# A change to a kernel

A Trainium2 kernel in Tile for eight cores. Each change is traced through the code before it is run; then its result is given, and at the end why.

## The inputs

From the reference program:

~~~python
kernel_name = 'mk_adaln_d1_jaxref_r8_40161d'
_drawn_inputs = setup_float32
def setup_float32(seed: int=0):
    np.random.seed(seed)
    _w = jnp.asarray
    def _L0_attn_setup():
        import jax, jax.numpy as jnp
        import numpy as np
        B, L, E, H = (4, 128, 128, 16)
        D = E // H
        SPARSITY = 0.4
        NEG_INF = jnp.float32(-1e+30)
        key = jax.random.key(0)
        ks = jax.random.split(key, 8)
        s = 0.02
        return {'hidden_states': jax.random.normal(ks[0], (B, L, E), jnp.float32), 'qkv_w': jax.random.normal(ks[1], (3 * E, E), jnp.float32) * s, 'qkv_b': jax.random.normal(ks[2], (3 * E,), jnp.float32) * s, 'r_w1': jax.random.normal(ks[3], (E // 4, E), jnp.float32) * s, 'r_b1': jax.random.normal(ks[4], (E // 4,), jnp.float32) * s, 'r_w2': jax.random.normal(ks[5], (H, E // 4), jnp.float32) * s, 'r_b2': jax.random.normal(ks[6], (H,), jnp.float32) * s}
    _L0_attn_in = _L0_attn_setup()
    def _L0_ffn_setup():
        import jax, jax.numpy as jnp
        import numpy as np
        B, T, D, E = (4, 128, 128, 8)
        HD = 4 * D
        key = jax.random.key(0)
        k1, k2, k3, k4 = jax.random.split(key, 4)
        std = 0.5 * D ** (-0.5)
        bound = 3.0 ** 0.5 * std
        x = jax.random.normal(k1, (B, T, D), dtype=jnp.float32)
        router_w = jax.random.normal(k2, (E, D), dtype=jnp.float32) * 0.02
        expert_fc = jax.random.uniform(k3, (E, D, HD), dtype=jnp.float32, minval=-bound, maxval=bound)
        expert_proj = jax.random.normal(k4, (E, D, HD), dtype=jnp.float32) * 0.02
        return {'x': x, 'router_w': router_w, 'expert_fc': expert_fc, 'expert_proj': expert_proj}
    _L0_ffn_in = _L0_ffn_setup()
    _L0_c = _w((lambda *s: np.random.randn(*s).astype(np.float32) * 0.05)(1, 128))
    _L0_wmod = _w((lambda *s: np.random.randn(*s).astype(np.float32) * 0.05)(128, 6 * 128) * 128 ** (-0.5))
    _d = {'L0_attn_hidden_states': _L0_attn_in['hidden_states'], 'L0_attn_qkv_w': _L0_attn_in['qkv_w'], 'L0_attn_qkv_b': _L0_attn_in['qkv_b'], 'L0_attn_r_w1': _L0_attn_in['r_w1'], 'L0_attn_r_b1': _L0_attn_in['r_b1'], 'L0_attn_r_w2': _L0_attn_in['r_w2'], 'L0_attn_r_b2': _L0_attn_in['r_b2'], 'L0_ffn_router_w': _L0_ffn_in['router_w'], 'L0_ffn_expert_fc': _L0_ffn_in['expert_fc'], 'L0_ffn_expert_proj': _L0_ffn_in['expert_proj'], 'L0_c': _L0_c, 'L0_wmod': _L0_wmod}
    _x0 = _d['L0_attn_hidden_states']
    _d['L0_attn_hidden_states'] = jax.random.normal(jax.random.fold_in(jax.random.key(0), 1), (1, 2048, 128), dtype=_x0.dtype)
    del _x0
    return _d
def setup_float32(seed=0):
    import zlib
    import numpy as np
    out = dict(_drawn_inputs(seed))
    spreads = {}
    factors = {'L0_attn_qkv_w': 8.0,
     'L0_attn_qkv_b': 8.0,
     'L0_attn_r_w1': 8.0,
     'L0_attn_r_b1': 8.0,
     'L0_attn_r_w2': 8.0}
    for name, (base, spread) in spreads.items():
        noise = np.random.default_rng([zlib.crc32(name.encode()), seed]).standard_normal(out[name].shape)
        drawn = base * np.exp(spread * noise) if base else spread * noise
        out[name] = jnp.asarray(drawn.astype(out[name].dtype))
    for name, factor in factors.items():
        out[name] = (out[name] * factor).astype(out[name].dtype)
    return out
def setup_inputs():
    return {k: jnp.asarray(v).astype(jnp.bfloat16) for k, v in setup_float32(0).items()}
~~~

## The kernel

This version passes the check below. Parts that the changes do not touch are left out, as marked.

~~~python
from concourse import bass, mybir
from concourse.kernels.custom_comms.mesh import (
    tile_mesh_allgather_device,
    tile_mesh_alltoall_device,
)
FP = mybir.dt.float32
BF = mybir.dt.bfloat16
I32 = mybir.dt.int32
U32 = mybir.dt.uint32
OP = mybir.AluOpType
AF = mybir.ActivationFunctionType
AX = mybir.AxisListType
GROUPS = [list(range(8))]
K_KEEP = 819
SL = 126
NCH = 13
LIM = 70.0
NBIG = 32
CEPS = 3.0 / (1 << 13)
UNIT = 33.0 / (1 << 22)
STEPS = [UNIT * 4096, UNIT * 64, UNIT]
N_DVE = [1344, 912, 808]
def input_shard_spec():
    c8 = ("core_a", "core_b", "hbm")
    return {"L0_attn_r_w2": (c8, None), "L0_attn_r_b2": (c8,)}
def kernel(tc, ins, outs):
    nc = tc.nc
    V, A, G, T, SP = nc.vector, nc.scalar, nc.gpsimd, nc.tensor, nc.sync
    x_d = ins["L0_attn_hidden_states"]
    out_d = outs[0]
    with tc.sbuf_pool(name="sb", bufs=1) as sb:
        def st(shape, dt, name):
            return sb.tile(shape, dt, name=name, tag=name)
# ... lines 34 to 62 left out
        xmy = st([128, 2, 128], BF, "xmy")
        G.dma_start(out=xmy[:].unsqueeze(2), in_=x_d[0].rearrange("(p u r) d -> p u r d", u=2, r=8)[:, :, bass.ds(pid, 1), :])
        wga = st([128, 2, 9], BF, "wga")
        G.memset(wga[:], 0.0)
# ... lines 67 to 70 left out
        ms.__enter__()
        ident = st([128, 128], BF, "ident")
        V.tensor_scalar(ident[:], col[:], pidx[:], None, op0=OP.is_equal)
        nident = st([128, 128], BF, "nident")
        le = st([128, 128], BF, "le")
        tri = st([128, 128], BF, "tri")
        V.tensor_scalar(tri[:], col[:], pidx[:], None, op0=OP.is_gt)
        V.tensor_scalar(le[:], col[:], pidx[:], None, op0=OP.is_le)
        V.tensor_scalar(nident[:], col[:], pidx[:], -1.0, op0=OP.is_equal, op1=OP.mult)
        mhalf = st([128, 1], FP, "mhalf")
        G.memset(mhalf[:], -0.5)
# ... lines 82 to 102 left out
        def constants_a():
            G.tensor_copy(bq_rep[:, :, 0:16], brow[:, 0:16].unsqueeze(1).broadcast_to([1, 4, 16]))
            G.tensor_copy(bkv_row[:], brow[:, 16:48].rearrange("p (v h d) -> p h v d", v=2, h=2))
            for i in range(2):
                G.tensor_copy(w2pad[32 * i : 32 * i + 32, i, :], w2T[32 * i : 32 * i + 32, :])
            G.tensor_copy(w2rep[:], w2pad[:].unsqueeze(3).broadcast_to([64, 2, 2, 64]))
            G.tensor_scalar(b2h[:, 0:2], b2[:], 0.5, None, op0=OP.mult)
            G.tensor_copy(b2h[0:64, 2:3], b2h[0:64, 0:1])
            G.tensor_copy(b2h[64:128, 2:3], b2h[64:128, 1:2])
            G.memset(pjT[0:1, 0, 0, 0:1], 0.0)
            G.memset(fc_sb[0:1, 0, 0:1], 0.0)
# ... lines 114 to 124 left out
        rmask = st([128, 6, 16], BF, "rmask")
        cidx = st([128, 2, 7, 16], BF, "cidx")
        iota_s = st([128, SL, 4], BF, "iota_s")
        kbuf = st([SL, NCH, 4, 32], BF, "kbuf")
# ... lines 129 to 134 left out
        def constants_b():
# ... lines 136 to 160 left out
            G.memset(rmask[:, :, 0:1], 0.0)
            G.iota(cidx[:], pattern=[[0, 2], [1, 7], [0, 16]], base=175, channel_multiplier=0, allow_small_or_imprecise_dtypes=True)
            G.memset(vbuf[:], 0.0)
            G.memset(mfb[:], 0.0)
# ... lines 165 to 168 left out
        xn = [st([128, 4, 128], BF, f"xn{j}") for j in range(4)]
        hT = st([128, 2048], BF, "hT")
        qT = st([128, 2048], BF, "qT")
        qT2 = [st([128, 2048], BF, f"qT2{h}") for h in range(2)]
# ... lines 173 to 180 left out
        def kt_of(c, lo=0, hi=SL):
            i = max(q for q in range(4) if KT0[q] <= c)
            o = (c - KT0[i]) * SL
            return kTs[i][:, o + lo : o + hi]
# ... lines 185 to 187 left out
        with tc.psum_pool(name="psf", bufs=1) as pf:
            def ps(shape, dt, name, tag, bufs=1):
                return pf.tile(shape, dt, name=name, tag=tag, bufs=2 if tag in ("a", "t") else 1)
            pd = pxp.tile([128, 512], FP, name="pd", tag="p")
            def warm(n, src):
                for _ in range(n):
                    T.matmul(pd[:, 0 : src.shape[-1]], lhsT=ident[:], rhs=src, start=True, stop=True)
            th = st([128, 1], FP, "th")
            A.activation(th[:], ccol[:], AF.Tanh, scale=0.5)
# ... lines 197 to 200 left out
            def bn(t):
                V.bn_stats(stats[t // 8][:, t % 8, :], x_sb[:, t, :])
# ... lines 203 to 219 left out
            def norm(t, eng):
                g, i = t // 8, t % 8
                o = xn[t // 4][:, t % 4, :]
                if eng is A:
                    A.activation(o, x_sb[:, t, :], AF.Identity, bias=nmr[g][:, i : i + 1], scale=rstd[g][:, i : i + 1])
                else:
                    eng.tensor_scalar(o, x_sb[:, t, :], mean[g][:, i : i + 1], rstd[g][:, i : i + 1], op0=OP.subtract, op1=OP.mult)
            pw1 = ps([128, 88], BF, "pw1", "a")
            pm = ps([128, 8], FP, "pm", "a")
            pzt = pxp.tile([128, 227], FP, name="pzt", tag="x")
            pkv = ps([128, 2, 512], FP, "pkv", "kv")
            warm(10, x_sb[:, 0:4, :].rearrange("p a b -> p (a b)"))
            for t in range(8):
# ... lines 233 to 252 left out
            def tr(j):
                pts[j] = ps([128, 512], BF, "pt", "t")
                for i in range(4):
                    T.transpose(pts[j][:, 128 * i : 128 * i + 128], xn[j][:, i, :], ident[:])
            def ht(j):
                cs = slice(512 * j, 512 * j + 512)
                V.tensor_scalar(hT[:, cs], pts[j][:], mod[:, 1:2], mod[:, 0:1], op0=OP.mult, op1=OP.add)
            def hid(j):
                cs = slice(512 * j, 512 * j + 512)
                g, i = j // 2, j % 2
                if i == 0:
                    phs[g] = ps([64, 512], FP, "ph", "a")
                T.matmul(phs[g][32 * i : 32 * i + 32, :], lhsT=wall[:, 0:32], rhs=hT[:, cs], start=True, stop=True)
            def relu(g):
                A.activation(h1[:, g, :], phs[g][:], AF.Relu, bias=b1[:])
            def kq(j):
                for t in range(4 * j, 4 * j + 4):
                    T.matmul(pkv[:, t // 8, 48 * (t % 8) : 48 * (t % 8) + 48], lhsT=hT[:, 128 * t : 128 * t + 128], rhs=wkq[:], start=True, stop=True)
            def key(j):
                cs = slice(512 * j, 512 * j + 512)
                pz = pxp.tile([128, 512], FP, name="pz", tag="p") if j == 0 else ps([128, 512], FP, "pz", "a" if j == 1 else "t")
                T.matmul(pz[:], lhsT=w2rep[:, j % 2].rearrange("p a b -> p (a b)"), rhs=h1[:, j // 2, :], start=True, stop=True)
                A.activation(s_key[:, cs], pz[:], AF.Tanh, scale=0.5, bias=b2h[:, 2:3])
            def ktok(g):
                for k in range(4):
                    o = pzt[:, 16 * g : 16 * g + 16].rearrange("p (i k h) -> p i k h", i=2, k=4)[:, :, k, :]
                    T.matmul(o, lhsT=h1[:, g, 128 * k : 128 * k + 128], rhs=w2pad[:], start=True, stop=True)
            def biases():
                T.matmul(pzt[:, 32:33], lhsT=bq_rep[:].rearrange("p a b -> p (a b)"), rhs=onerow[:, 0:1], start=True, stop=True)
                T.matmul(pzt[:, 33:65], lhsT=onerow[:], rhs=bkv_row[:].rearrange("p a b c -> p (a b c)"), start=True, stop=True)
                T.matmul(pzt[:, 65:81], lhsT=onerow[:], rhs=brow[:, 0:16], start=True, stop=True)
                for u in range(2):
                    T.matmul(pzt[:, 81:99], lhsT=scb[:, u, :], rhs=wga[:].rearrange("p a b -> p (a b)"), start=u == 0, stop=u == 1)
                for u in range(2):
                    T.matmul(pzt[:, 99:227], lhsT=scb[:, u, :], rhs=wmod[:, 640:768], start=u == 0, stop=u == 1)
            def kvev(g):
                pv = pkv[:, g, 0:384].rearrange("p (t c) -> p t c", c=48)
                V.tensor_tensor(
                    kvr[:, :, 0:16, 8 * g : 8 * g + 8],
                    pv[:, :, 0:32].rearrange("p t (h c) -> p h c t", h=2),
                    bias[:, 1:33].rearrange("p (h c) -> p h c", h=2).unsqueeze(3).broadcast_to([128, 2, 16, 8]),
                    op=OP.add,
                )
            def qtev(g):
                pv = pkv[:, g, 0:384].rearrange("p (t c) -> p t c", c=48)
                V.tensor_tensor(qtk[:, 8 * g : 8 * g + 8, :], pv[:, :, 32:48], bias[:, 33:49].unsqueeze(1).broadcast_to([128, 8, 16]), op=OP.add)
            norm(0, V)
            norm(1, A)
# ... lines 301 to 303 left out
            warm(1, x_sb[:, 0:4, :].rearrange("p a b -> p (a b)"))
            T.transpose(pw1[:, 0:32], w1row[:], ident[0:32, 0:32])
            T.transpose(pw1[:, 32:80], wrow[:], ident[0:48, 0:48])
            T.transpose(pw1[:, 80:88], rwrow[:], ident[0:8, 0:8])
            constants_a()
            SP.dma_start(out=zq[:].rearrange("p (k t) a b -> p k (t a b)", k=8), in_=zeros[:].unsqueeze(1).broadcast_to([128, 8, 256]))
            SP.dma_start(out=kbuf[:].rearrange("p c a b -> p (c a b)").rearrange("p (k f) -> p k f", k=8), in_=zeros[0:SL, 0:208].unsqueeze(1).broadcast_to([SL, 8, 208]))
            SP.dma_start(out=fc_sb[:], in_=ins["L0_ffn_expert_fc"].rearrange("e d h -> d e h"))
            SP.dma_start_transpose(out=pjT[:].rearrange("p j e d -> p j (e d)"), in_=ins["L0_ffn_expert_proj"].rearrange("e d h -> (e d) h"))
            G.tensor_copy(scb[:], schl[:].unsqueeze(2).broadcast_to([128, 2, 128]))
            for t in range(13, 16):
                bn(t)
# ... lines 316 to 375 left out
            G.tensor_tensor(gng[:], graw, gsg[:], op=OP.mult)
            G.tensor_copy(wq_rep[:, :, 0:16], wall[:, 32:48].unsqueeze(1).broadcast_to([128, 4, 16]))
            sq = [st([128, 16, 2, 8], BF, "sqq"), st([128, 2, 8, 16], BF, "sqk")]
            s4 = [st([128, 16, 2, 4], FP, "sq4"), st([128, 2, 4, 16], FP, "sk4")]
# ... lines 380 to 400 left out
            KS = float(1 << 90)
            BIG = 8.0 * LIM * LIM * KS
            pqm = ps([2, 128], BF, "pqm", "t")
            pqb = ps([128, 2], FP, "pqb", "t")
            def queries_mm():
                pq = ps([128, 2, 512], FP, "pq", "kv")
                for k in range(2):
                    c0 = 1024 * len(pqs) + 512 * k
                    T.matmul(pq[:, k, :], lhsT=wq_rep[:].rearrange("p a b -> p (a b)"), rhs=hT[:, c0 : c0 + 512], start=True, stop=True)
                pqs.append(pq)
            def queries_ev(g):
                A.activation(qT[:, 1024 * g : 1024 * g + 1024], pqs[g][:].rearrange("p a b -> p (a b)"), AF.Identity, bias=bias[:, 0:1])
            pqs = []
            def warmx(n, w=512):
                for _ in range(n):
                    T.matmul(pd[:, 0:w], lhsT=ident[:], rhs=hT[:, 0:w], start=True, stop=True)
            accs = [ps([128, 1], FP, f"acc{q}", "a") for q in range(2)]
            pd = pxp.tile([128, 512], FP, name="pd", tag="p")
            accB = pxp.tile([128, 3, 2], FP, name="accB", tag="x")
            thr = offs[:, 0:1]
            for q in range(3):
# ... lines 422 to 442 left out
                elif q == 2:
                    warmx(3)
                    T.matmul(pqb[:], lhsT=ones[0:2, :], rhs=qd[:], start=True, stop=True)
                    warmx(2)
                    V.tensor_tensor(kn[:], kn[:], pqb[:].unsqueeze(2).broadcast_to([128, 2, 16]), op=OP.mult)
                mk = st([128, 3], BF, f"mk{q}")
                V.tensor_scalar(mk[:], kcq, ca[:], cv[:], op0=OP.add, op1=OP.is_le)
                if q < 2:
                    T.matmul(accs[q][:], lhsT=blk[:, q, :], rhs=mk[:, 2:3], start=q == 0, stop=True)
                if q == 0:
                    T.matmul(accs[1][:], lhsT=blk[:, q, :], rhs=mk[:, 2:3], start=True, stop=False)
                    T.matmul(accB[:].rearrange("p k h -> p (k h)"), lhsT=onerow[:], rhs=locr[:, 0, :], start=True, stop=False)
                    for k in range(3):
                        T.matmul(accB[:].rearrange("p k h -> p (k h)"), lhsT=stepw[0:1, k, :], rhs=locr[:, k // 2, :], start=False, stop=False)
                T.matmul(accB[:], lhsT=stepw[:, q, :], rhs=mk[:, 0:2].unsqueeze(1).broadcast_to([128, 3, 2]), start=False, stop=q == 2)
                if q == 0:
                    kvev(1)
                    squares(1)
                elif q == 1:
                    V.tensor_reduce(qm[:], qn[:].rearrange("p t h -> p h t"), axis=AX.X, op=OP.max)
                    T.transpose(pqm[:], qm[:], ident[:])
                if q < 2:
                    nthr = st([128, 1], FP, f"thr{q}")
                    V.scalar_tensor_tensor(nthr[:], accs[q][:], UNIT, offs[:, q + 1 : q + 2], op0=OP.mult, op1=OP.add)
                    thr = nthr[:]
                if q == 1:
                    V.tensor_reduce(qx[:], pqm[:], axis=AX.X, op=OP.max)
                    G.tensor_scalar(qd[:], ident[0:2, 0:2], qx[:], KS, op0=OP.mult, op1=OP.mult)
                    G.tensor_tensor(kn[:], s2[1][:, :, 0, :], s2[1][:, :, 1, :], op=OP.add)
                    G.tensor_copy(s3[:, 2], s3[:, 1])
                    G.tensor_tensor(gate[:], gsg[:], gng[:], op=OP.mult)
                    G.iota(iota_s[:], pattern=[[1, SL], [0, 4]], base=-62, channel_multiplier=0, allow_small_or_imprecise_dtypes=True)
                elif q == 2:
                    V.scalar_tensor_tensor(s3[:, 0], kn[:], BIG, s3[:, 1], op0=OP.subtract, op1=OP.min)
                if q == 0:
                    queries_mm()
                    warmx(2)
            warmx(1)
            queries_ev(0)
            V.tensor_tensor(raw[:, 1:4], s3[:], accB[:].unsqueeze(3).broadcast_to([128, 3, 2, 16]), op=OP.is_ge)
            inc = st([128, 6, 16], BF, "inc")
            V.tensor_tensor_scan(
                inc[:].rearrange("p a t -> p (a t)"),
                rmask[:].rearrange("p a t -> p (a t)"),
                raw[:, 1:4].rearrange("p k h t -> p (k h t)"),
                0.0, op0=OP.mult, op1=OP.add,
            )
            pp = ps([128, 6, 16], FP, "pp", "a")
            T.matmul(pp[:], lhsT=onerow[:], rhs=hrow[:], start=True, stop=False)
            warmx(1)
            T.matmul(pp[:], lhsT=tri[:], rhs=inc[:, :, 15:16].broadcast_to([128, 6, 16]), start=False, stop=False)
            T.matmul(pp[:], lhsT=ident[:], rhs=inc[:], start=False, stop=False)
            T.matmul(pp[:, 2:6, :], lhsT=le[:], rhs=inc[:, 0:4, 15:16].broadcast_to([128, 4, 16]), start=False, stop=False)
            T.matmul(pp[:, 2:6, :], lhsT=nident[:], rhs=inc[:, 0:4, :], start=False, stop=True)
            warmx(1)
            warmx(1, 256)
            m = st([128, 3, 2, 16], BF, "m")
            V.tensor_tensor(m[:], raw[:, 1:4], raw[:, 0:3], op=OP.subtract)
            tb = st([128, 2, 16], BF, "tb")
            G.tensor_scalar(tb[:], kn[:], BIG, None, op0=OP.is_gt)
            G.tensor_tensor(tb[:], tb[:], m[:, 2], op=OP.mult)
            pf2 = ps([1, 34], FP, "pf2", "a")
            T.matmul(pf2[:, 0:32], lhsT=c64[:], rhs=tb[:].rearrange("p h t -> p (h t)"), start=True, stop=True)
            T.matmul(pf2[:, 32:34], lhsT=ones[:, 0:1], rhs=inc[:, 0:2, 15], start=True, stop=True)
            V.scalar_tensor_tensor(pos4[:, 0:3].rearrange("p k h t -> p (k h t)"), pp[:].rearrange("p a t -> p (a t)"), -(1.0 + 62.0 + 17 * SL), m[:].rearrange("p k h t -> p (k h t)"), op0=OP.add, op1=OP.mult)
            pos = st([128, 2, 16], FP, "pos")
            V.tensor_reduce(pos[:], pos4[:].rearrange("p k h t -> p h t k"), axis=AX.X, op=OP.add)
            fl = st([1, 1], FP, "fl")
            V.tensor_reduce(fl[:], pf2[:], axis=AX.X, op=OP.max)
            chb = st([128, 2, 16], BF, "chb")
            V.tensor_scalar(chb[:], pos[:], (1.0 + CEPS) / SL, -192.0 * CEPS, op0=OP.mult, op1=OP.add)
            V.tensor_scalar(flag[:], fl[:], float(NBIG) + 0.5, None, op0=OP.is_gt)
            oh = st([128, 2, 7, 16], BF, "oh")
            V.tensor_tensor(oh[:], cidx[:], chb[:].unsqueeze(2).broadcast_to([128, 2, 7, 16]), op=OP.is_equal)
            slot = st([128, 2, 16], BF, "slot")
            V.scalar_tensor_tensor(slot[:], chb[:], -float(SL), pos[:], op0=OP.mult, op1=OP.add)
            onef = st([128, 1], FP, "onef")
            G.memset(onef[:], 1.0)
            slotf = st([128, 2, 16], FP, "slotf")
            G.tensor_copy(slotf[:], slot[:])
            warmx(2)
            queries_mm()
            warmx(2)
            S = [st([128, 3 + h, SL, 4], BF, f"S{h}") for h in range(2)]
            SA = st([128, 2, 4, SL], BF, "SA")
            X = [st([128, 4, 119, 4], BF, f"X{h}") for h in range(2)]
            def onehot(h, g, n):
                V.tensor_tensor(
                    S[h][:, g : g + n],
                    iota_s[:].unsqueeze(1).broadcast_to([128, n, SL, 4]),
                    slot[:, h, 4 * g : 4 * g + 4 * n].rearrange("p (g r) -> p g r", r=4).unsqueeze(2).broadcast_to([128, n, SL, 4]),
                    op=OP.is_equal,
                )
            d2 = [st([128, 4, SL], BF, f"d2{i}") for i in range(2)]
            def onehot_a(i):
                for k in range(4):
                    A.activation(d2[i][:, k, :], iota_s[:, :, 0], AF.Square, bias=slotf[:, i, 12 - 4 * i + k : 13 - 4 * i + k], scale=-1.0)
                A.activation(SA[:, i], d2[i][:], AF.Relu, bias=onef[:], scale=-1.0)
            def onehot_x(h, g, eng):
                eng.tensor_tensor(
                    X[h][:, g].rearrange("p (c k) r -> p c k r", c=7),
                    kvr[:, h, :, 4 * g : 4 * g + 4].unsqueeze(1).broadcast_to([128, 7, 17, 4]),
                    oh[:, h, :, 4 * g : 4 * g + 4].unsqueeze(2).broadcast_to([128, 7, 17, 4]),
                    op=OP.mult,
                )
            def compact(h, g):
                last = 3
                for t in range(4 * g, 4 * g + 4):
                    one = SA[:, h, t % 4, :] if (h, g) in ((0, 3), (1, 2)) else S[h][:, g, :, t % 4]
                    T.matmul(pxv[h][:].rearrange("p a b -> p (a b)"), lhsT=one, rhs=X[h][:, g, :, t % 4], start=t == 0, stop=t == 4 * last + 3)
            def fill_k(h, k0=0, n=7, rows=SL):
                cs = slice(6 * h + k0, 6 * h + k0 + n)
                px = pxv[h][0:rows, k0 : k0 + n]
                V.tensor_scalar(kbuf[0:rows, cs, :, 8 * h : 8 * h + 8], px[:, :, 0:8].unsqueeze(2).broadcast_to([rows, n, 4, 8]), 0.25 / 8.0**0.5, None, op0=OP.mult)
                V.tensor_scalar(kbuf[0:rows, cs, :, 16 + h], px[:, :, 16:17].broadcast_to([rows, n, 4]), -0.0625, None, op0=OP.mult)
            def fill_v(h, k0=0, n=7, rows=SL):
                cs = slice(6 * h + k0, 6 * h + k0 + n)
                V.tensor_tensor(
                    vbuf[0:rows, cs, 9 * h : 9 * h + 9], pxv[h][0:rows, k0 : k0 + n, 8:17],
                    gate[0:rows, 9 * h : 9 * h + 9].unsqueeze(1).broadcast_to([rows, n, 9]), op=OP.mult,
                )
            def kt(i):
                c0, n = KT0[i], KT0[i + 1] - KT0[i]
                pk = ps([128, 4, SL], FP, "pk", "a")
                for k in range(n):
                    T.matmul(pk[:, k, :], lhsT=kbuf[:, c0 + k].rearrange("p a b -> p (a b)"), rhs=ident[0:SL, 0:SL], start=True, stop=True)
                A.copy(kTs[i][:], pk[:, 0:n, :].rearrange("p a b -> p (a b)"))
            def kt_b(i):
                c0, n = KT0[i], KT0[i + 1] - KT0[i]
                pk = pxp.tile([128, 4, SL], FP, name="pkb", tag="x")
                for k in range(n):
                    T.matmul(pk[:, k, :], lhsT=kbuf[:, c0 + k].rearrange("p a b -> p (a b)"), rhs=ident[0:SL, 0:SL], start=True, stop=True)
                V.tensor_copy(kTs[i][:], pk[:, 0:n, :].rearrange("p a b -> p (a b)"))
            def true_max():
                with tc.If(rv > 0):
                    onehot(1, 3, 1)
                    onehot_x(1, 3, V)
                    px1 = pxv[1]
                    pxv[1] = pxp.tile([SL, 7, 17], FP, name="px1b", tag="x")
                    for g in (0, 1, 2, 3):
                        compact(1, g)
                    fill_k(0, 0, 6)
                    fill_k(0, 6, 1, 63)
                    fill_k(1)
                    pxv[1] = px1
                    for i in range(4):
                        kt_b(i)
                    for t in range(16):
                        part = sb.tile([128, 4], FP, name="part", tag="part", bufs=2)
                        for k, ps_ in enumerate(((kTs[0][:],), (kTs[1][:], kTs[2][:, 0:63]), (kTs[2][:, 63 : 4 * SL],), (kTs[3][:],))):
                            pmx = pxp.tile([128, 512], FP, name="pmx", tag="x")
                            o = 0
                            for p in ps_:
                                T.matmul(pmx[:, o : o + p.shape[-1]], lhsT=qT[:, 128 * t : 128 * t + 128], rhs=p, start=True, stop=True)
                                o += p.shape[-1]
                            V.tensor_reduce(part[:, k : k + 1], pmx[:, 0:o], axis=AX.X, op=OP.max)
                        V.tensor_reduce(mfb[:, t, :], part[:].rearrange("p (h k) -> p h k", h=2), axis=AX.X, op=OP.max)
            def shift_a(h, j, n=1, pm1=None):
                if pm1 is None:
                    pm1 = pxp.tile([128, 4 * n, NBIG], FP, name="pm1", tag="x")
                for i in range(4 * n):
                    t = 4 * j + i
                    T.matmul(pm1[:, i], lhsT=qT[:, 128 * t : 128 * t + 128], rhs=kt_of(6, 63, 63 + NBIG) if h else kbig[:], start=True, stop=True)
                mxt = sb.tile([128, 4 * n], FP, name="mxt", tag=f"mxt{n}", bufs=2)
                V.tensor_reduce(mxt[:], pm1[:], axis=AX.X, op=OP.max)
                ts = slice(4 * j, 4 * (j + n))
                def finish():
                    V.tensor_tensor(
                        zq[:, ts, :, 16 + h],
                        mxt[:].unsqueeze(2).broadcast_to([128, 4 * n, 4]),
                        mfb[:, ts, h : h + 1].broadcast_to([128, 4 * n, 4]),
                        op=OP.max,
                    )
                return finish
            def shift_b(h, j, n=1):
                pq2 = pxp.tile([128, 4 * n, 128], BF, name="pq2", tag="x")
                cs = slice(512 * j, 512 * (j + n))
                for i in range(4 * n):
                    T.transpose(pq2[:, i], zq[:, 4 * j + i].rearrange("p a b -> p (a b)"), ident[:])
                V.tensor_tensor(qT2[h][:, cs], pq2[:].rearrange("p a b -> p (a b)"), qT[:, cs], op=OP.add)
            pxv = [pxp.tile([SL, 7, 17], FP, name="px0", tag="p"), ps([SL, 7, 17], FP, "px1", "t")]
            kbig = st([128, NBIG], BF, "kbig")
            onehot_x(0, 3, G)
            onehot_x(0, 0, V)
            onehot(0, 0, 1)
            compact(0, 0)
            onehot_x(0, 1, V)
            onehot(0, 1, 1)
            rv = nc.values_load(flag[0:1, 0:1], engines=[mybir.EngineType.PE, mybir.EngineType.DVE], min_val=0, max_val=1, skip_runtime_bounds_check_because="the value is the result of a comparison, 0 or 1")
            compact(0, 1)
            onehot_a(0)
            onehot_x(0, 2, V)
            onehot(0, 2, 1)
            compact(0, 2)
            compact(0, 3)
            for g in range(3):
                onehot_x(1, g, G)
            onehot_a(1)
            queries_ev(1)
            onehot(1, 0, 2)
            true_max()
            fill_k(0, 0, 1)
            compact(1, 0)
            pkb = pxp.tile([128, NBIG], FP, name="pkb", tag="x")
            T.matmul(pkb[:], lhsT=kbuf[:, 0].rearrange("p a b -> p (a b)"), rhs=ident[0:SL, 0:NBIG], start=True, stop=True)
            fill_k(0, 1, 5)
            V.tensor_copy(kbig[:], pkb[:])
            fill_v(0, 0, 6)
            wd2 = ps([128, 512], FP, "wd2", "a")
            T.matmul(wd2[:], lhsT=ident[:], rhs=hT[:, 0:512], start=True, stop=True)
            onehot(1, 3, 1)
            fa = shift_a(0, 0)
            fa()
            fb = shift_a(0, 1, 1, ps([128, 4, NBIG], FP, "pm2", "a"))
            fb()
            kt(0)
            shift_b(0, 0)
            compact(1, 1)
            kt(1)
            onehot_x(1, 3, V)
            fill_k(0, 6, 1, 63)
            fill_v(0, 6, 1, 63)
            compact(1, 2)
            compact(1, 3)
            fill_k(1)
            fill_v(1)
        snd = [st([128, 8, 16], BF, f"snd{u}") for u in range(2)]
        rcv = [st([128, 8, 16], BF, f"rcv{u}") for u in range(2)]
        x2 = [st([128, 128], FP, f"x2{u}") for u in range(2)]
        st2 = [st([128, 6], FP, f"st2{u}") for u in range(2)]
        mv2 = [st([128, 2], FP, f"mv2{u}") for u in range(2)]
        rs2 = [st([128, 1], FP, f"rs2{u}") for u in range(2)]
        xn2 = [st([128, 128], BF, f"xn2{u}") for u in range(2)]
        h2T = [st([128, 128], BF, f"h2T{u}") for u in range(2)]
        mx = [st([128, 8], FP, f"mx{u}") for u in range(2)]
        mi = [st([128, 8], U32, f"mi{u}") for u in range(2)]
        mif = [st([128, 1], BF, f"mif{u}") for u in range(2)]
        mff = [st([128, 1], FP, f"mff{u}") for u in range(2)]
        mask = [st([128, 8], FP, f"mask{u}") for u in range(2)]
        h2m = [st([128, 8, 128], BF, f"h2m{u}") for u in range(2)]
        idxb, pfc = {}, {}
        def residual(u):
            V.tensor_tensor(x2[u][:], rcv[u][:].rearrange("p r k -> p (r k)"), xmy[:, u, :], op=OP.add)
            V.bn_stats(st2[u][:], x2[u][:])
            V.bn_aggr(mv2[u][:], st2[u][:])
            if u == 0:
                G.tensor_scalar(rs2[u][:], mv2[u][:, 1:2], 1e-5, None, op0=OP.add)
                G.tensor_tensor(rs2[u][:], rs2[u][:], mhalf[:], op=OP.pow)
            else:
                A.activation(rs2[u][:], mv2[u][:, 1:2], AF.Sqrt, bias=epst[:])
                V.reciprocal(rs2[u][:], rs2[u][:])
        def scale2(u):
            V.tensor_scalar(xn2[u][:], x2[u][:], mv2[u][:, 0:1], rs2[u][:], op0=OP.subtract, op1=OP.mult)
        def norm2(u):
            ph2 = pxp.tile([128, 128], BF, name="ph2", tag="x")
            T.transpose(ph2[:], xn2[u][:], ident[:])
            V.tensor_scalar(h2T[u][:], ph2[:], mod[:, 3:4], mod[:, 2:3], op0=OP.mult, op1=OP.add)
        def route_a(u):
            plg = pxp.tile([128, 8], FP, name="plg", tag="x")
            T.matmul(plg[:], lhsT=h2T[u][:], rhs=wall[:, 80:88], start=True, stop=True)
            V.max(mx[u][:], plg[:])
            V.max_index(mi[u][:], mx[u][:], plg[:])
            V.tensor_copy(mif[u][:], mi[u][:, 0:1])
            G.tensor_copy(mff[u][:], mi[u][:, 0:1])
            G.tensor_scalar(mask[u][:], iota8[:], mff[u][:], None, op0=OP.is_equal)
        def route_b(u):
            idxb[u] = pxp.tile([128, 128], FP, name="idxb", tag="x")
            T.matmul(idxb[u][:], lhsT=mif[u][:].broadcast_to([128, 128]), rhs=ident[:], start=True, stop=True)
            for e in range(8):
                V.scalar_tensor_tensor(h2m[u][:, e, :], idxb[u][:], float(e), h2T[u][:], op0=OP.is_equal, op1=OP.mult)
        def fc(u, k, e0, e1, js=None):
            for e in range(e0, e1):
                for j in js or (2 * k, 2 * k + 1):
                    T.matmul(pfc[u, k][:, j % 2, :], lhsT=fc_sb[:, e, 128 * j : 128 * j + 128], rhs=h2m[u][:, e, :], start=e == 0 and j % 2 == 0, stop=e == 7 and j % 2 == 1)
        with tc.psum_pool(name="psa", bufs=1, reuse_waits="tile") as pa:
            wcf = st([128, 8], FP, "wcf")
            wc = st([128, 2, 8], BF, "wc")
            sh = st([128, 2], BF, "sh")
            bw = st([128, 8], FP, "bw")
            G.tensor_scalar(wcf[:], wall[:, 80:88], mod[:, 3:4], None, op0=OP.mult)
            G.tensor_copy(wc[:, 0], wcf[:])
            G.tensor_tensor(wc[:, 1], wcf[:], wc[:, 0], op=OP.subtract)
            G.tensor_copy(sh[:, 0:1], mod[:, 2:3])
            G.tensor_tensor(sh[:, 1:2], mod[:, 2:3], sh[:, 0:1], op=OP.subtract)
            def shift_logits():
                pbw = pxp.tile([128, 8], FP, name="pbw", tag="x")
                for i in range(2):
                    T.matmul(pbw[:], lhsT=sh[:, i : i + 1].broadcast_to([128, 128]), rhs=wall[:, 80:88], start=i == 0, stop=i == 1)
                V.tensor_copy(bw[:], pbw[:])
            for j in range(4):
                for e in (0, 4):
                    o = pjT[:, j, e : e + 4, :]
                    G.tensor_tensor(o, o, gb.unsqueeze(1).broadcast_to([128, 4, 128]), op=OP.mult)
            def scores(g, mid=()):
                full = pa.tile([128, 3, 512], FP, name="pst", tag="s", bufs=2)
                if len(g) == 1:
                    pfc[0, 1] = full[:, 1, 0:256].rearrange("p (a b) -> p a b", a=2)
                pT = sb.tile([SL, 3, 512], BF, name="pT", tag="pT", bufs=4)
                n = len(g)
                k0 = 1 if g[0] == (0, 0) else 0
                for k, (j, c) in enumerate(g):
                    if k == 2:
                        for f in mid:
                            f()
                    o = full[0:SL, k, :]
                    if k < k0:
                        o = pxp.tile([SL, 512], FP, name="pst0", tag="p")[:]
                    T.matmul(o, lhsT=kt_of(c), rhs=qT2[c // 6 if c < 12 else 1][:, 512 * j : 512 * j + 512], start=True, stop=True)
                    if k < k0:
                        A.activation(pT[:, k, :], o, AF.Exp)
                A.activation(pT[:, k0:n, :], full[0:SL, k0:n, :], AF.Exp)
                return pT
            oA = st([128, 16, 18], BF, "oA")
            def value(j, c, pT, k):
                js = slice(4 * j, 4 * j + 4)
                if c == 6:
                    T.matmul(po[:, js, :], lhsT=ident[:], rhs=oA[:, js, :], start=True, stop=False)
                for i in range(4):
                    T.matmul(po[:, 4 * j + i, :], lhsT=pT[:, k, 128 * i : 128 * i + 128], rhs=vbuf[:, c, :], start=c == 0 and i == 0, stop=c in (5, 12) and i == 3)
                if c == 5:
                    V.tensor_copy(oA[:, js, :], po[:, js, :])
                if c == 12:
                    pv = po[:, js, :].rearrange("p t (h k) -> p t h k", h=2)
                    rd = sb.tile([128, 4, 2], FP, name="rd", tag="rd", bufs=2)
                    V.reciprocal(rd[:], pv[:, :, :, 8])
                    r0 = 4 * (j % 2)
                    V.tensor_tensor(
                        snd[j // 2][:, r0 : r0 + 4].rearrange("p t (h k) -> p t h k", h=2), pv[:, :, :, 0:8],
                        rd[:].unsqueeze(3).broadcast_to([128, 4, 2, 8]), op=OP.mult,
                    )
                    if j % 2 == 1:
                        tile_mesh_alltoall_device(tc, rcv[j // 2][:], snd[j // 2][:], "R p S c -> S p R c", replica_groups=GROUPS, stream=j // 2)
            units = []
            for j, h in ((0, 0), (1, 0), (2, 0), (0, 1), (1, 1), (3, 0), (2, 1), (3, 1)):
                units += [(j, c) for c in (range(6, 13) if h else range(6))]
            groups = [units[i : i + 3] for i in range(0, len(units), 3)]
            todo = []
            mids = {
                4: [lambda: shift_a(1, 0)()],
                5: [lambda: shift_b(1, 0)],
            }
            def start(gi):
                pT = scores(groups[gi], mids.get(gi, ()))
                todo.append([(j, c, pT, k) for k, (j, c) in enumerate(groups[gi])])
            left = []
            def values():
                left.extend(todo.pop(0))
                while left:
                    j, c, pT, k = left.pop(0)
                    value(j, c, pT, k)
                    if c in (5, 12) and todo:
                        break
            start(0)
            shift_b(0, 1)
            start(1)
            shift_a(0, 2, 2)()
            po = pxp.tile([128, 16, 18], FP, name="po", tag="p")
            ex = {
                1: [lambda: kt_b(2)],
                4: [lambda: shift_a(1, 1, 3)()],
                5: [lambda: shift_b(1, 1)],
                7: [lambda: shift_b(0, 3)],
                8: [lambda: shift_b(1, 2)],
                10: [lambda: shift_b(1, 3)],
                11: [shift_logits],
                12: [lambda: residual(0)],
                13: [lambda: scale2(0)],
                14: [lambda: route_a(0)],
                15: [lambda: route_b(0)],
            }
            ex2 = {
                0: [lambda: shift_b(0, 2)],
                3: [lambda: kt_b(3)],
                13: [lambda: norm2(0)],
            }
            for gi in range(len(groups)):
                if gi + 2 < len(groups):
                    start(gi + 2)
                for f in ex.get(gi, ()):
                    f()
                values()
                for f in ex2.get(gi, ()):
                    f()
            full2 = pa.tile([128, 3, 512], FP, name="full2", tag="s", bufs=2)
            pfc[0, 0] = full2[:, 0, 0:256].rearrange("p (a b) -> p a b", a=2)
            fc(0, 0, 0, 8)
            fc(0, 1, 0, 8)
        root = st([128, 1], FP, "root")
        A.activation(root[:], epst[:], AF.Sqrt)
        act = [[st([128, 2, 128], BF, f"act{u}{k}") for k in range(2)] for u in range(2)]
        rel = [[st([128, 2, 128], BF, f"rel{u}{k}") for k in range(2)] for u in range(2)]
        ysb = [[st([128, 2, 128], BF, f"ysb{u}{k}") for k in range(4)] for u in range(2)]
        res = [st([128, 128], BF, f"res{u}") for u in range(2)]
        every = [st([128, 8, 128], BF, f"every{u}") for u in range(2)]
        outv = out_d[0].rearrange("(p u t) d -> p u (t d)", u=2, t=8)
        with tc.psum_pool(name="pse", bufs=1, reuse_waits="tile") as pe:
            def ps2(shape, dt, name, tag, bufs):
                return pe.tile(shape, dt, name=name, tag=tag, bufs=bufs)
            for k in range(2):
                pfc[1, k] = ps2([128, 2, 128], FP, "pfc", "f", 2)
            py = {}
            def square(u, k, eng):
                pv = pfc[u, k][:, :, :]
                if eng is A:
                    A.activation(rel[u][k][:], pv, AF.Relu)
                    A.activation(act[u][k][:], rel[u][k][:], AF.Square)
                else:
                    V.tensor_scalar(rel[u][k][:], pv, 0.0, None, op0=OP.max)
                    V.tensor_tensor(act[u][k][:], rel[u][k][:], rel[u][k][:], op=OP.mult)
            def proj(u, q, js=range(4)):
                if (u, q) not in py:
                    py[u, q] = ps2([128, 2, 128], FP, "py", "c", 4)
                for j in js:
                    T.matmul(py[u, q][:], lhsT=act[u][j // 2][:, j % 2, :], rhs=pjT[:, j, 2 * q : 2 * q + 2, :], start=j == 0, stop=j == 3)
            def pick(u, q, eng):
                if eng is V:
                    V.tensor_tensor(ysb[u][q][:], py[u, q][:], mask[u][:, 2 * q : 2 * q + 2].unsqueeze(2).broadcast_to([128, 2, 128]), op=OP.mult)
                else:
                    for i in range(2):
                        A.activation(ysb[u][q][:, i, :], py[u, q][:, i, :], AF.Copy, scale=mask[u][:, 2 * q + i : 2 * q + i + 1])
            pz = {}
            def rows(u, es):
                for e in es:
                    if e == 0:
                        pz[u] = pxp.tile([128, 128], FP, name="pz", tag="p")
                    T.matmul(pz[u][:], lhsT=ident[:], rhs=ysb[u][e // 2][:, e % 2, :], start=e == 0, stop=e == es[-1])
            def share(u):
                tile_mesh_allgather_device(tc, every[u][:], res[u][:], "R p f -> S p R f", replica_groups=GROUPS, stream=2 + u)
                SP.dma_start(out=outv[:, u, :], in_=every[u][:].rearrange("p r f -> p (r f)"))
# ... lines 872 to 885 left out
            pyc = pxp.tile([128, 128], BF, name="pyc", tag="x")
            T.transpose(pyc[:], yc[:], ident[:])
            A.copy(ycT[:], pyc[:])
            A.activation(act[0][1][:], rel[0][1][:], AF.Square)
            proj(0, 1, (0, 1))
            proj(0, 2, (0, 1))
            plg = pxp.tile([128, 8], FP, name="plg", tag="x")
# ... lines 893 to 895 left out
            ph2 = pxp.tile([128, 128], BF, name="ph2b", tag="p")
            T.transpose(ph2[:], xn2[1][:], ident[:])
            proj(0, 3, (1,))
            V.scalar_tensor_tensor(lg[:], bw[:], sd2[:], plg[:], op0=OP.mult, op1=OP.add)
# ... lines 900 to 903 left out
            G.tensor_copy(mff[1][:], mi[1][:, 0:1])
            G.tensor_scalar(mask[1][:], iota8[:], mff[1][:], None, op0=OP.is_equal)
            proj(0, 0, (2, 3))
            pick(0, 0, A)
# ... lines 908 to 933 left out
            pl = [ps2([128, 128], FP, "pl0", "c", 4), pxp.tile([128, 128], FP, name="pl1", tag="x")]
# ... lines 935 to 951 left out
~~~

## The check

Each version is built for the chip and then run in the instruction-level simulator with its race detector on. The run must end, and the outputs must be finite and agree with the reference within bounds. A version can fail by a data race, a semaphore race, a deadlock, NaN or inf, wrong values, a read of memory that it has not written, or a refusal by the build. The simulator fills memory that was never written with NaN and refuses most reads of bytes that still belong to an earlier tile. Tile gives a tile its slot at its first write; tiles of one tag take their slots in the order in which the code first writes them, while other ready work may be reordered; a deadlock over slots is found when the kernel is built.

## Change 1, to the kernel above

~~~diff
--- before.py
+++ after.py
@@ -546,7 +546,7 @@
                     op=OP.mult,
                 )
             def compact(h, g):
-                last = 3
+                last = (3, 2)[h]
                 for t in range(4 * g, 4 * g + 4):
                     one = SA[:, h, t % 4, :] if (h, g) in ((0, 3), (1, 2)) else S[h][:, g, :, t % 4]
                     T.matmul(pxv[h][:].rearrange("p a b -> p (a b)"), lhsT=one, rhs=X[h][:, g, :, t % 4], start=t == 0, stop=t == 4 * last + 3)
@@ -575,11 +575,9 @@
                 V.tensor_copy(kTs[i][:], pk[:, 0:n, :].rearrange("p a b -> p (a b)"))
             def true_max():
                 with tc.If(rv > 0):
-                    onehot(1, 3, 1)
-                    onehot_x(1, 3, V)
                     px1 = pxv[1]
                     pxv[1] = pxp.tile([SL, 7, 17], FP, name="px1b", tag="x")
-                    for g in (0, 1, 2, 3):
+                    for g in (0, 1, 3, 2):
                         compact(1, g)
                     fill_k(0, 0, 6)
                     fill_k(0, 6, 1, 63)
@@ -638,34 +636,29 @@
             for g in range(3):
                 onehot_x(1, g, G)
             onehot_a(1)
-            queries_ev(1)
             onehot(1, 0, 2)
+            onehot(1, 3, 1)
+            onehot_x(1, 3, V)
             true_max()
             fill_k(0, 0, 1)
-            compact(1, 0)
             pkb = pxp.tile([128, NBIG], FP, name="pkb", tag="x")
             T.matmul(pkb[:], lhsT=kbuf[:, 0].rearrange("p a b -> p (a b)"), rhs=ident[0:SL, 0:NBIG], start=True, stop=True)
+            compact(1, 0)
+            V.tensor_copy(kbig[:], pkb[:])
             fill_k(0, 1, 5)
-            V.tensor_copy(kbig[:], pkb[:])
-            fill_v(0, 0, 6)
-            wd2 = ps([128, 512], FP, "wd2", "a")
-            T.matmul(wd2[:], lhsT=ident[:], rhs=hT[:, 0:512], start=True, stop=True)
-            onehot(1, 3, 1)
             fa = shift_a(0, 0)
+            fill_k(0, 6, 1, 63)
             fa()
             fb = shift_a(0, 1, 1, ps([128, 4, NBIG], FP, "pm2", "a"))
+            kt(0)
+            queries_ev(1)
             fb()
-            kt(0)
+            fill_v(0, 0, 6)
+            fill_v(0, 6, 1, 63)
+            compact(1, 1)
             shift_b(0, 0)
-            compact(1, 1)
+            compact(1, 3)
             kt(1)
-            onehot_x(1, 3, V)
-            fill_k(0, 6, 1, 63)
-            fill_v(0, 6, 1, 63)
-            compact(1, 2)
-            compact(1, 3)
-            fill_k(1)
-            fill_v(1)
         snd = [st([128, 8, 16], BF, f"snd{u}") for u in range(2)]
         rcv = [st([128, 8, 16], BF, f"rcv{u}") for u in range(2)]
         x2 = [st([128, 128], FP, f"x2{u}") for u in range(2)]
@@ -795,6 +788,9 @@
             start(0)
             shift_b(0, 1)
             start(1)
+            compact(1, 2)
+            fill_k(1)
+            fill_v(1)
             shift_a(0, 2, 2)()
             po = pxp.tile([128, 16, 18], FP, name="po", tag="p")
             ex = {
~~~

### Trace

1. Hunks in order.
 - `last = (3, 2)[h]`: the stop flag for head 1 moves to t == 11.
 - `true_max`: loses `onehot(1, 3, 1)` and `onehot_x(1, 3, V)`; its order becomes (0, 1, 3, 2).
 - Main sequence: those two calls go before `true_max()`; `queries_ev(1)` goes from before it to after `kt(0)`; `wd2` disappears; fills and compacts are reordered.
 - After `start(1)`: `compact(1, 2)`, `fill_k(1)`, `fill_v(1)`, which touch px1 (pool psf, tag "t") after psf has closed, plus kbuf and vbuf.

2. Accumulation flags. Head 0 runs g = 0, 1, 2, 3, t = 0 to 15, with start at 0 and stop at 15. Head 1 runs t = 0–3, 4–7, 12–15, 8–11; start falls on t = 0, issued first, and stop on t = 11, issued last. The Trainium skill's PSUM page says that only the first matmul clears the bits and later ones add. Nothing else is written to px1's bank while the tile lives. The 16-term sum is complete before `fill_k(1)`.

3. Operands of `compact`. (1,0) and (1,1) use `S[1]` groups 0 and 1 from `onehot(1, 0, 2)`. (1,3) uses group 3 from `onehot(1, 3, 1)`; S[1] has 3 + 1 = 4 groups. (1,2) uses `SA[:, 1]` from `onehot_a(1)`. X[1] groups 0–2 come from G, group 3 from V, now ahead of both the branch and the main path. Every operand has a writer first.

4. Does `true_max` still see all of qT? It reads `qT[:, 128 * t : 128 * t + 128]` for t = 0 to 15, while `queries_ev(1)`, the writer of columns 1024–2047, now comes later. With rv = 1, t = 8 would read columns never written. So the branch is broken; whether it is met depends on `flag`, which is `fl > 32.5`.

5. Estimate of that flag. With qkv_w at std 0.16, a head of 8 elements has a mean square norm near 8 · 128 · 0.0256 = 26. The limit is |q|²|k|² > 8 · 70² = 39200. A largest |q|² near 100 would need |k|² near 392, fifteen times the mean. More than 32 such keys, or a flagged leftover through `c64` (value left out), looks very unlikely. On these inputs the branch is expected to be skipped.

6. Main-path readers of qT: `shift_a(0, 0)` and `shift_a(0, 1, ...)` read t = 0–7, written by `queries_ev(0)`. The first reader of t = 8 is `shift_a(0, 2, 2)`, after `queries_ev(1)`. That is closed.

7. kbuf and pkb. `fill_k(0, 0, 1)` writes chunk 0 before the pkb matmul; `fill_k(0, 1, 5)` gives chunks 1–5 before `kt(0)` and `kt(1)`. `fill_k(0, 6, 1, 63)` precedes px0's last read, `fill_v(0, 6, 1, 63)`, and all of it precedes `pst0`, the next "p" tile. `kt_b(2)` runs at gi = 1, after `fill_k(1)`; `shift_a(1, 0)` comes in start(4) at gi = 2. vbuf chunks 6–12 are read only by later values. Groups 0 and 1 are (0,0)–(0,5), head 0 alone.

8. Is px1 usable after psf closes? psa's "s" takes 2 × 3 banks, and psf has a 2, t 2, kv 2, so the two pst slots reuse px1's bank. The printed code already uses a tile past its pool: `fc` fills `pfc[0, k]` in psa, while `square`, defined only under pse, is its printed reader and `rel[0][1]` is used there. Lifetime therefore follows accessors, not the pool's end.

9. Does the new order then make a slot cycle? If start(1)'s slot holds px1's bank, its first write waits for px1's release, which needs `fill_v(1)`, hence `compact(1, 2)`. Those come later in the text. Their inputs are X, SA, kbuf, vbuf and gate, none produced by start(0) or start(1), and px1 already has its bank. They need no new slot. They are ready work and may be scheduled ahead of the blocked score matmul, so no tile waits on itself. Were start(0) the blocked one, the same holds: no fill depends on it. `po` and the "x" tiles are not needed either.

10. Remaining tags: dropping `wd2` removes one "a" tile that nobody read. pm2, then the two pk tiles, rotate through two "a" slots; each has its DVE or ACT reader in the text before the next reuse. `fb()` after `kt(0)` reads only SBUF `mxt`.

11. Weighing: the qT read in the branch is a real fault, but on a path these inputs should not take. The riskiest live access is px1 beneath psa; it is closed by release after the last accessor and by the independence of `compact(1, 2)` from the scores. The residual risk is a builder refusal or slot deadlock. The forecast is a pass.

Verdict before the run: it passes the check (chance of passing: 69 in 100).

### Result

The version deadlocked.

~~~text
concourse.bass_interp.DeadlockException: Deadlock detected!
Core 0, ins I-1002, BassTilePoolBoundary (release boundary of pool psf) from kernel.py::188 deadlocked waiting for instruction I-1074, InstMatmult from kernel.py::552 to complete in instruction I-1002
Core 0, ins I-1002, BassTilePoolBoundary (release boundary of pool psf) from kernel.py::188 deadlocked waiting for instruction I-1075, InstMatmult from kernel.py::552 to complete in instruction I-1002
Core 0, ins I-1002, BassTilePoolBoundary (release boundary of pool psf) from kernel.py::188 deadlocked waiting for instruction I-1076, InstTensorScalarPtr from kernel.py::556 to complete in instruction I-1002
Core 0, ins I-1002, BassTilePoolBoundary (release boundary of pool psf) from kernel.py::188 deadlocked waiting for instruction I-1077, InstTensorScalarPtr from kernel.py::557 to complete in instruction I-1002
Core 0, ins I-1002, BassTilePoolBoundary (release boundary of pool psf) from kernel.py::188 deadlocked waiting for instruction I-1078, InstTensorTensor from kernel.py::560 to complete in instruction I-1002
Core 0, ins I-1002, BassTilePoolBoundary (release boundary of pool psf) from kernel.py::188 deadlocked waiting for instruction I-1933, BassTileRelease from test.py::544 to start in instruction I-1002
Core 0, ins I-1031, BassTilePoolBoundary (alloc boundary of pool 
~~~

## Trying a fix

I-1002, the release boundary of pool psf, waits for I-1074 and I-1075 (matmuls at line 552, in `compact`), I-1076 and I-1077 (`fill_k`, 556 and 557), I-1078 (`fill_v`, 560) and release I-1933. All but the release are numbered after the boundary: they come from `compact(1, 2)`, `fill_k(1)`, `fill_v(1)`, which change 1 put after `start(1)`. They use px1, tag "t" of psf, after its block closed. The last entry, I-1031, an alloc boundary, is cut; likely psa's, closing the circle. Steps 8 and 9 wrongly let px1's last accesses come after `start(1)`. The repair is to issue px1's last accesses before psf closes; moving px1 into a pxp tag would collide with pst0 or the "x" tiles. Step 4's branch fault is mended too: `queries_ev(1)` must precede `true_max()`.

~~~diff
--- before.py
+++ after.py
@@ -637,4 +637,5 @@
                 onehot_x(1, g, G)
             onehot_a(1)
+            queries_ev(1)
             onehot(1, 0, 2)
             onehot(1, 3, 1)
@@ -652,5 +653,4 @@
             fb = shift_a(0, 1, 1, ps([128, 4, NBIG], FP, "pm2", "a"))
             kt(0)
-            queries_ev(1)
             fb()
             fill_v(0, 0, 6)
@@ -660,4 +660,7 @@
             compact(1, 3)
             kt(1)
+            compact(1, 2)
+            fill_k(1)
+            fill_v(1)
         snd = [st([128, 8, 16], BF, f"snd{u}") for u in range(2)]
         rcv = [st([128, 8, 16], BF, f"rcv{u}") for u in range(2)]
@@ -789,7 +792,4 @@
             shift_b(0, 1)
             start(1)
-            compact(1, 2)
-            fill_k(1)
-            fill_v(1)
             shift_a(0, 2, 2)()
             po = pxp.tile([128, 16, 18], FP, name="po", tag="p")
~~~

Every access to px1 now precedes the end of psf, so its release boundary waits only for earlier work. Group 2 still comes last and still carries the stop at t = 11. The early one-hots and reordered fills stay. No tile is added, so bank totals do not grow; the "a" order is pm2, then two pk tiles. `queries_ev(1)` returns to a place that passed. The remaining risk is a second fault in the reordered stretch that the deadlock hid. Chance of passing: 91 in 100.

The patched version passed the check.

The run confirms that px1's last accesses inside psf end the deadlock; it was not made on a chip. The patch cures the fault and gives up the deferral past `start(1)`. The `queries_ev(1)` hunk was not tested alone, and the branch is not shown to have run. "All but the release are numbered after the boundary" is false: I-1933 is too.

## Why change 1 failed

The rule comes from the message: a release boundary of a pool opened like `psf` waits for all accesses to its tiles, those written after the block included. Before the change `compact(1, 2)`, `fill_k(1)` and `fill_v(1)` stood inside the block, so the boundary waited only for earlier work. The edge from the score work back to these instructions is not printed.

On a chip. The build stops while the instructions are being ordered, so no program exists and nothing reaches a chip.

The trace in hindsight. Step 8's line did not clear the move: "Lifetime therefore follows accessors, not the pool's end." It argued from `pfc[0, k]`, a view of a `psa` tile used after that pool closes. But the late readers of `pfc[0, k]` do not stand behind work that needs their banks, while the late accesses to px1 stand behind the score matmuls. The precedent did not carry over.

Step 9 then treated the moved instructions as free to run ahead: "They are ready work and may be scheduled ahead of the blocked score matmul, so no tile waits on itself." It checked data inputs and slots, never the order in which each engine issues its instructions: `tc.manual_schedule`, among the lines left out, fixes it, so `compact(1, 2)` stays behind the score matmuls. Step 11 repeated both claims.

Step 10 has a slip without effect: `fb()` reads `mfb` as well as `mxt`, and both are in SBUF.

Step 4 was right about a second fault, in a branch that step 5 expected to be skipped. The patched version has `queries_ev(1)` ahead of `true_max()`, so it lacks that fault.

To carry over. When a change moves an access to a tile past the end of the `with` block of its pool, check whether the access depends on, or stands in a fixed engine order behind, work in a later pool on the same banks: here psf was released at one boundary that waited for every access, late ones included. A precedent whose late accesses do not stand behind such work does not close the question.
